# A change to a kernel

A Trainium2 kernel in raw Bass. Each change is traced through the code before it is run; then its result is given, and at the end why.

## The inputs

From the reference program:

~~~python
kernel_name = 'mk_gps_d2_gnn_r16_b4cb25'
~~~

The reference program's inputs, by name, type and shape:

~~~text
x: float32 [6250, 256]
src: int32 [106250]
dst: int32 [106250]
L0_gnn_W: float32 [256, 8, 32]
L0_gnn_att_src: float32 [8, 32]
L0_gnn_att_dst: float32 [8, 32]
L0_gnn_bias: float32 [256]
L0_mix_Wqkv: float32 [768, 256]
L0_mix_ln1_g: float32 [256]
L0_mix_ln1_b: float32 [256]
L0_mix_W1: float32 [256, 256]
L0_mix_b1: float32 [256]
L0_mix_W2: float32 [256, 256]
L0_mix_b2: float32 [256]
L0_mix_ln2_g: float32 [256]
L0_mix_ln2_b: float32 [256]
L0_ffn_router_w: float32 [8, 256]
L0_ffn_w1: float32 [8, 256, 256]
L0_ffn_b1: float32 [8, 256]
L0_ffn_w2: float32 [8, 256, 256]
L0_ffn_b2: float32 [8, 256]
L1_gnn_W1: float32 [4, 64, 256]
L1_gnn_a1: float32 [4, 128]
L1_gnn_W2: float32 [256, 256]
L1_gnn_a2: float32 [512]
L1_mix_W_qkv: float32 [256, 768]
L1_mix_b_qkv: float32 [768]
L1_mix_W_out: float32 [256, 256]
L1_mix_b_out: float32 [256]
L1_ffn_W1: float32 [256, 1024]
L1_ffn_b1: float32 [1024]
L1_ffn_Wg: float32 [1024, 8]
L1_ffn_bg: float32 [8]
L1_ffn_Wd: float32 [8, 1024, 256]
L1_ffn_bd: float32 [8, 256]
~~~

## The kernel

This version passes the check below. Parts that the changes do not touch are left out, as marked.

~~~python
from contextlib import ExitStack
import numpy as np
import concourse.bass as bass
from concourse import mybir
F32 = mybir.dt.float32
I32 = mybir.dt.int32
U32 = mybir.dt.uint32
BF16 = mybir.dt.bfloat16
ALU = mybir.AluOpType
ACT = mybir.ActivationFunctionType
AX = mybir.AxisListType
N = 6250
NB = 49
NP = NB * 128
LAST = N - 48 * 128
E = 106250
NT = 832
NS = NT + 48
NSP = 896
NW = 37
BIG = 1e30
ENGINES = ("sync", "scalar", "vector", "tensor", "gpsimd")
class Queues:
    def __init__(self, nc, ctx):
        self.nc, self.ctx = nc, ctx
        self.q = {e: [] for e in ENGINES}
        self.n_sems = 0
        self.sem = {}
        self.count = {}
        self.dmas = []
        self.phase("p")
    def new_sem(self, name):
        self.n_sems += 1
        return self.ctx.enter_context(self.nc.semaphore(f"{name}_{self.n_sems}"))
    def phase(self, name, engines=ENGINES):
        for e in engines:
            self.sem[e] = self.new_sem(f"{name}_{e}")
            self.count[e] = 0
    def op(self, eng, fns, *waits):
        if not isinstance(fns, (list, tuple)):
            fns = [fns]
        self.count[eng] += 1
        self.q[eng].append(([w for w in waits if w], fns, self.sem[eng], 1))
        return (self.sem[eng], self.count[eng])
    def free(self, eng, fn):
        self.q[eng].append(([], [fn], None, 0))
    def last(self, eng):
        return (self.sem[eng], self.count[eng]) if self.count[eng] else None
    def dma(self, eng, slot, fn, *waits):
        slot.n += 16
        self.q[eng].append(([w for w in waits if w], [fn], slot.sem, 16))
        return (slot.sem, slot.n)
    def barrier(self, name, *slots, pool=True):
        engines = ENGINES if pool else ENGINES[:-1]
        marks = [self.last(e) for e in engines] + [(s.sem, s.n) for s in slots if s.n]
        for e in engines:
            self.q[e].append(([m for m in marks if m], [], None, 0))
        self.phase(name, engines)
    def play(self, eng, e):
        seen = {}
        for waits, fns, sem, inc in self.q[eng]:
            for s, v in waits:
                if seen.get(id(s), 0) < v:
                    e.wait_ge(s, v)
                    seen[id(s)] = v
            for f in fns:
                r = f(e)
            if inc:
                r.then_inc(sem, inc)
class Slot:
    def __init__(self, Q, name):
        self.sem, self.n = Q.new_sem(name), 0
class Ring:
    def __init__(self, aps):
        self.aps, self.i = aps, 0
        self.freed = [() for _ in aps]
    def get(self):
        k = self.i % len(self.aps)
        self.i += 1
        assert self.freed[k] is not None, "a buffer is still in use"
        w, self.freed[k] = self.freed[k], None
        return k, self.aps[k], w
    def free(self, k, *tokens):
        self.freed[k] = tokens
def pipeline(gens):
    gens, live = list(gens), []
    while gens or live:
        if gens:
            live.append(gens.pop(0))
        for g in list(live):
            try:
                next(g)
            except StopIteration:
                live.remove(g)
class Arena:
    def __init__(self, t, size):
        self.t, self.size, self.at = t, size, 0
    def reset(self, at=0):
        self.at = at
    def take(self, *shape, dt=F32):
        n = int(np.prod(shape))
        words = n if dt in (F32, I32, U32) else (n + 1) // 2
        words += words % 2
        assert self.at + words <= self.size, (self.at, words, self.size)
        v = self.t[:, self.at:self.at + words]
        self.at += words
        if dt != F32:
            v = v.bitcast(dt)
        v = v[:, 0:n]
        if len(shape) == 2:
            v = v.rearrange("p (a b) -> p a b", b=shape[1])
        elif len(shape) == 3:
            v = v.rearrange("p (a b c) -> p a b c", b=shape[1], c=shape[2])
        return v
def program(nc, A, out, debug=None):
    ctx = ExitStack()
    with ctx:
        def sb(name, shape, dt=F32):
            return ctx.enter_context(nc.sbuf_tensor(name, shape, dt))
        Q = Queues(nc, ctx)
        op, dma = Q.op, Q.dma
        X = sb("X", [128, NB, 256])
        ART = sb("AR", [128, 33500])
        AR = Arena(ART, 33500)
        ident = sb("ident", [128, 128])
        iota_n = sb("iota_n", [128, 128])
        iota8 = sb("iota8", [128, 8])
# ... lines 128 to 130 left out
        REL = sb("REL", [128, NSP])
        SRCI = sb("SRCI", [128, NSP], I32)
        HI = sb("HI", [128, NSP])
        WORDS = sb("WORDS", [1, NW], I32)
        iota_p = sb("iota_p", [128, 1])
        ADS = sb("ADS", [128, NB * 8])
        ASS = sb("ASS", [128, NB])
        AD3 = sb("AD3", [128, NB * 32], BF16)
        AS3 = [sb(f"AS3_{i}", [128, NB], BF16) for i in range(3)]
        FAX = sb("FAX", [128, 392])
        rows4 = sb("rows4", [1, 4, 128])
        MV = sb("MV", [128, NB, 2])
        RS = sb("RS", [128, NB])
        BN = sb("BN", [128, 8, 6])
        banks = [ctx.enter_context(nc.psum_tensor(f"ps{i}", [128, 512], F32)) for i in range(8)]
        def scratch(name, shape, dt=F32):
            return nc.dram_tensor(name, shape, dt, kind="Internal").ap()
# ... lines 148 to 153 left out
        D_h = scratch("D_h", (NP, 256))
# ... lines 155 to 159 left out
        slots = [Slot(Q, f"d{i}") for i in range(12)]
        wslots = [Slot(Q, f"w{i}") for i in range(4)]
# ... lines 162 to 164 left out
        ARK = sb("ARK", [128, 256])
        O0 = sb("O0", [128, NB])
        gslots = [Slot(Q, f"g{i}") for i in range(12)]
        def copy_act(o, i):
            return lambda e: e.activation(o, i, ACT.Copy)
        def tt(o, a, b, f):
            return lambda e: e.tensor_tensor(o, a, b, f)
        def ts(o, a, s1, s2, f1, f2=None):
            if f2 is None:
                return lambda e: e.tensor_scalar(o, a, s1, None, f1)
            return lambda e: e.tensor_scalar(o, a, s1, s2, f1, f2)
        def stt(o, a, s, b, f1, f2):
            return lambda e: e.scalar_tensor_tensor(out=o, in0=a, scalar=s, in1=b, op0=f1, op1=f2)
        def rcp(o, i):
            return lambda e: e.reciprocal(o, i)
        def top8(o, i):
            return lambda e: e.max(o, i)
        def top8_at(o, v, i):
            return lambda e: e.max_index(o, v, i)
        def gelu(o, i, b):
            return lambda e: e.activation(o, i, ACT.Gelu, bias=b)
        def cp(o, i):
            return lambda e: e.tensor_copy(o, i)
        def mm(o, l, r, start=True, stop=True):
            return lambda e: e.matmul(o, l, r, start=start, stop=stop)
        def tr(o, i, k=128):
            return lambda e: e.transpose(o, i, ident[0:k, 0:k])
        def chain(*fns):
            t = None
            for f in fns:
                t = op("vector", f, Q.last("vector"))
            return t
        class Loader:
            def __init__(self):
                self.toks = []
            def load(self, o, i):
                s = slots[len(self.toks) % len(slots)]
                self.toks.append(dma("sync", s, lambda e: e.dma_start(o, i), (s.sem, s.n) if s.n else None))
                return self.toks[-1]
        L = Loader()
# ... lines 205 to 303 left out
        def stats():
            for b in range(NB):
                op("vector", (lambda b: lambda e: e.bn_stats(BN[:, b % 8, :], X[:, b, :]))(b), Q.last("vector"))
                op("vector", (lambda b: lambda e: e.bn_aggr(MV[:, b, :], BN[:, b % 8, :]))(b), Q.last("vector"))
        def rstd():
            a = op("scalar", lambda e: e.activation(RS[:, :], MV[:, :, 1], ACT.Sqrt, bias=eps[:, 0:1]), Q.last("vector"))
            return op("vector", lambda e: e.reciprocal(RS[:, :], RS[:, :]), a)
        def ring(n, *shape):
            return Ring([AR.take(*shape) for _ in range(n)])
        def xn_of(o, b):
            return ts(o, X[:, b, :], MV[:, b, 0:1], RS[:, b:b + 1], ALU.subtract, ALU.mult)
        def transposed(src_of, dstT, r_x, r_ps, *w):
            toks = [None] * NB
            def one(b):
                k, xt, fw = r_x.get()
                v = op("vector", src_of(b, xt), *fw, *w)
                yield
                kp, ps, fp = r_ps.get()
                pe = op("tensor", [tr(ps[:, 0:128], xt[:, 0:128]), tr(ps[:, 128:256], xt[:, 128:256])], v, *fp)
                r_x.free(k, pe)
                yield
                a = op("scalar", copy_act(dstT[:, :, 128 * b:128 * b + 128], ps[:, 0:256].rearrange("p (k t) -> p k t", k=2)), pe)
                r_ps.free(kp, a)
                toks[b] = a
            pipeline(one(b) for b in range(NB))
            return toks
        def att_columns(WA, base, W_view, a_src, a_dst, H, L):
            D = 256 // H
            tmp = AR.take(256)
            wb = AR.take(2, 256)
            t = [L.load(wb[:, 0, :], a_src.partition_broadcast(128)), L.load(wb[:, 1, :], a_dst.partition_broadcast(128))]
            r = None
            for k in range(2):
                for n in range(2):
                    op("vector", tt(tmp[:, :], W_view[:, k, 0:256], wb[:, n, :], ALU.mult), *L.toks, Q.last("vector"))
                    r = chain((lambda k, n: lambda e: e.tensor_reduce(WA[:, k, base + n * H:base + (n + 1) * H], tmp[:, :].rearrange("p (h d) -> p h d", h=H), AX.X, ALU.add))(k, n))
            return r
        def tables(XT, toks, WA, H, D_row, D_as, ADS, r_o, r_ps, wslots, *w):
            def one(b):
                kp, ps, fp = r_ps.get()
                pe = op("tensor", [mm(ps[:, 0:256 + 2 * H], XT[:, k, 128 * b:128 * b + 128], WA[:, k, 0:256 + 2 * H], k == 0, k == 1) for k in range(2)], toks[b], *w, *fp)
                yield
                ko, o, fo = r_o.get()
                a = op("scalar", [copy_act(o[:, 0:256 + H], ps[:, 0:256 + H]), copy_act(ADS[:, b * H:b * H + H], ps[:, 256 + H:256 + 2 * H])], pe, *fo)
                r_ps.free(kp, a)
                yield
                s = wslots[b % len(wslots)]
                rows = slice(128 * b, 128 * b + 128)
                t = [dma("sync", s, lambda e: e.dma_start(D_row[rows, :], o[:, 0:256]), a),
                     dma("sync", s, lambda e: e.dma_start(D_as[rows, :], o[:, 256:256 + H]), a)]
                r_o.free(ko, t[-1])
            pipeline(one(b) for b in range(NB))
        def ln_tile(src, dst, g, bb, sm, *w):
            op("vector", lambda e: e.bn_stats(sm[:, 0:6], src), *w, Q.last("vector"))
            v = chain(lambda e: e.bn_aggr(sm[:, 6:8], sm[:, 0:6]))
            yield v
            a = op("scalar", lambda e: e.activation(sm[:, 8:9], sm[:, 7:8], ACT.Sqrt, bias=eps[:, 0:1]), v)
            yield a
            op("vector", lambda e: e.reciprocal(sm[:, 9:10], sm[:, 8:9]), a)
            v = chain(ts(dst, src, sm[:, 6:7], sm[:, 9:10], ALU.subtract, ALU.mult),
                      tt(dst, dst, g, ALU.mult), tt(dst, dst, bb, ALU.add))
            yield v
# ... lines 366 to 386 left out
        EDGE = ART[:, 26332:33500]
        def split3(x, parts, tmp, *w):
            v = op("vector", cp(parts[0], x), *w)
            v = chain(tt(tmp, x, parts[0], ALU.subtract), cp(parts[1], tmp), tt(tmp, tmp, parts[1], ALU.subtract), cp(parts[2], tmp))
            return v
        def place(H, C, J, s):
            return EDGE[:, (s % J * C + s // J) * H:(s % J * C + s // J + 1) * H]
        def gather_scores(H, C, J, D_as):
            toks = []
            for n in range(NSP):
                s = n % C * J + n // C
                g = gslots[n % 12]
                t = dma("gpsimd", g, (lambda s: lambda e: e.indirect_dma_start(
                    out=place(H, C, J, s), out_offset=None, in_=D_as,
                    in_offset=bass.IndirectOffsetOnAxis(ap=SRCI[:, s:s + 1], axis=0)))(s), (g.sem, g.n) if g.n else None)
                toks.append(t)
            return toks
        def onehots(D_t, r_b, r_t, slot0, use, count=NSP // 8):
            def one(q):
                kb, rb, fb = r_b.get()
                sl = slots[slot0 + q % len(r_b.aps)]
                w = dma("sync", sl, lambda e: e.dma_start(rb, D_t[8 * q:8 * q + 8, :].rearrange("s e -> (s e)").partition_broadcast(128)), *fb, (sl.sem, sl.n))
                yield
                kt, st, ft = r_t.get()
                v = op("vector", ts(st, rb, iota_p[:, 0:1], None, ALU.is_equal), w, *ft)
                r_b.free(kb, v)
                yield
                for i in range(8):
                    pe = use(8 * q + i, st[:, 128 * i:128 * i + 128], v)
                r_t.free(kt, pe)
            pipeline(one(q) for q in range(count))
        BY_ROW = 432
        def gnn(H, C, J, slope, D_row, name, gathered):
            W = J * 128
            assert C * H == 128 and C * J == NSP
            YW = 256 + H
            TS = {8: 32, 4: 16, 1: 4}[H]
            AR.reset()
            SC = AR.take(7168)
            B2 = AR.take(7170)
            ADV = SC[:, 0:NSP * H] if H > 1 else SC[:, 1024:1024 + NSP]
            FA = AR.take(7168, dt=BF16)
            FB = AR.take(7168, dt=BF16)
            r_b = Ring([AR.take(1024, dt=BF16) for _ in range(5)])
            r_t = Ring([AR.take(1024, dt=BF16) for _ in range(4)])
            SC, B2w, FA, FB = SC[:, 0:W], B2[:, 0:W], FA[:, 0:W], FB[:, 0:W]
            B1 = EDGE[:, 0:W]
# ... lines 434 to 438 left out
            KW = B2[:, 0:W + 2]
# ... lines 440 to 450 left out
            ASV = None
            if H == 1:
                ASV = SC
# ... lines 454 to 456 left out
                def use(s, st, v):
                    if s % 8 == 0:
                        box["k"], box["ps"], box["w"] = r_p.get()
                    ps = box["ps"]
                    pe = op("tensor", [mm(ps[:, 49 * (s % 8):49 * (s % 8) + 49], st, AS3[n][:, :], n == 0, n == 2) for n in range(3)], v, *box["w"])
                    if s % 8 == 7:
                        op("vector", tt(mk[:, :].rearrange("p (s b) -> p s b", b=49), iota_n[:, 0:49].unsqueeze(1).to_broadcast([128, 8, 49]),
                                        HI[:, s - 7:s + 1].unsqueeze(2).to_broadcast([128, 8, 49]), ALU.is_equal), Q.last("vector"))
                        op("vector", tt(mk[:, :], mk[:, :], ps[:, 0:392], ALU.mult), pe, Q.last("vector"))
                        v = chain((lambda s: lambda e: e.tensor_reduce(ASV[:, s - 7:s + 1], mk[:, :].rearrange("p (s b) -> p s b", b=49), AX.X, ALU.add))(s))
                        r_p.free(box["k"], v)
                    return pe
# ... lines 469 to 477 left out
            PER = 112 // H
# ... lines 479 to 486 left out
                def f(e):
                    return e.matmul(ps[:, 3 * H * i:3 * H * i + 3 * H], st, AD3[:, bass.ds(box[0], 3 * H)] if s < NS else AD3[:, 48 * TS:48 * TS + 3 * H],
                                    start=True, stop=True)
# ... lines 490 to 514 left out
            def segscan(o, x, F, rev):
                d = (lambda ap: ap[:, ::-1]) if rev else (lambda ap: ap)
                end = 0 if rev else W - 1
                scan = lambda init: (lambda e: e.tensor_tensor_scan(d(o), d(F), d(x), init, ALU.add, ALU.max))
                v = chain(lambda e: e.tensor_reduce(sm[:, 1:2], F, AX.X, ALU.min))
                op("vector", scan(-BIG), v, Q.last("scalar"))
                v = chain(cp(sm[:, 0:1], o[:, end:end + 1]))
                pe = op("tensor", [tr(banks[7][0:1, 0:128], sm[:, 0:1]), tr(banks[7][0:1, 128:256], sm[:, 1:2])], v)
                r = lambda i: row[0:1, i, :]
                op("vector", [cp(r(0).rearrange("p (h c) -> p h c", h=H), banks[7][0:1, 0:128].rearrange("p (c h) -> p h c", h=H)),
# ... lines 525 to 527 left out
                ch = r(3).rearrange("p (c h) -> p h c", h=H)
                v = chain(lambda e: e.tensor_tensor_scan(d(r(2)), d(r(1)), d(r(0)), -BIG, ALU.add, ALU.max),
                          cp(ch[:, :, 0:C - 1], hc[:, :, 1:C]) if rev else cp(ch[:, :, 1:C], hc[:, :, 0:C - 1]))
                pe = op("tensor", mm(banks[7][:, 256:257], row[0:1, 3, :], ones[0:1, 0:1]), v)
                op("vector", cp(sm[:, 2:3], banks[7][:, 256:257]), pe)
                return chain(scan(sm[:, 2:3]))
            segscan(B1, SC, FA, False)
            segscan(B2w, B1, FB, True)
            v = chain(tt(SC, SC, B2w, ALU.subtract))
            a = op("scalar", lambda e: e.activation(SC, SC, ACT.Exp), v)
            for j0 in range(0, J, 4):
                nj = min(4, J - j0)
                kp, ps, fp = rp.get()
                pe = op("tensor", [tr(ps[:, 128 * i:128 * i + 128], SC[:, 128 * (j0 + i):128 * (j0 + i) + 128]) for i in range(nj)], a, *fp)
                a2 = op("scalar", copy_act(E1[:, 128 * j0:128 * (j0 + nj)], ps[:, 0:128 * nj]), pe)
                rp.free(kp, a2)
            Q.barrier(name + "b", *slots, *gslots)
            AR.reset()
            Yf = AR.take(NB * YW)
            G = ring(10, YW if H == 1 else 256)
            M = ring(4, YW)
            S = ring(4, 128)
            rp = Ring(banks[0:8])
            if H == 1:
                op("vector", [(lambda g: lambda e: e.memset(g[:, 256:257], 1.0))(g) for g in G.aps])
            filled = Q.last("vector")
            state = {"y": op("vector", lambda e: e.memset(Yf, 0.0))}
            def step(s):
                kg, gt, fg = G.get()
                sl = gslots[s % 10]
                gk = dma("gpsimd", sl, lambda e: e.indirect_dma_start(
                    out=gt[:, 0:256], out_offset=None, in_=D_row,
                    in_offset=bass.IndirectOffsetOnAxis(ap=SRCI[:, s:s + 1], axis=0)), *fg)
                for _ in range(6):
# ... lines 562 to 564 left out
                if H == 1:
                    w = v = op("vector", ts(st[:, :], iota_n[:, :], REL[:, s:s + 1], ee, ALU.is_equal, ALU.mult), *fS)
                    mt, w = gt, gk
                else:
                    kM, mt, fM = M.get()
                    op("vector", ts(st[:, :], iota_n[:, :], REL[:, s:s + 1], None, ALU.is_equal), *fS)
                    w = op("scalar", copy_act(mt[:, 256:YW], ee), *fM)
                    v = op("vector", tt(mt[:, 0:256].rearrange("p (h d) -> p h d", h=H), gt[:, :].rearrange("p (h d) -> p h d", h=H),
                                            ee.unsqueeze(2).to_broadcast([128, H, 256 // H]), ALU.mult), gk, *fM)
# ... lines 574 to 585 left out
                def add(e):
                    o = Yf[:, bass.ds(box[0], YW)]
                    return e.tensor_tensor(o, ps[:, 0:YW], o, ALU.add)
# ... lines 589 to 592 left out
            Y = Yf.rearrange("p (b n) -> p b n", b=NB)
# ... lines 594 to 602 left out
        XT = AR.take(2, NP)
        WA = AR.take(2, 272)
# ... lines 605 to 609 left out
        KVB = AR.take(2, 132)
        L = Loader()
# ... lines 612 to 620 left out
        rp = Ring(banks[0:4])
        toks = transposed(lambda b, o: xn_of(o, b), XT, ring(3, 256), rp, Q.last("vector"))
        tables(XT, toks, WA, 8, D_h, D_as8, ADS, ring(4, 272), rp, wslots, wa)
        Q.barrier("mix0a", *slots, *wslots)
        gathered = gather_scores(8, 16, 56, D_as8)
# ... lines 626 to 628 left out
        rp = Ring(banks[0:4])
        acc = []
        def kv_tile(b):
            K = 128 if b < 48 else LAST
# ... lines 633 to 650 left out
        pipeline(kv_tile(b) for b in range(NB))
# ... lines 652 to 656 left out
        groups = [(4 * g, 4) for g in range(12)] + [(48, 1)]
# ... lines 658 to 665 left out
        rp = Ring(banks[0:8])
        def mix0_group(b0, nb):
            w = 128 * nb
            kq, qt, fq = rq.get()
# ... lines 670 to 723 left out
            sms = []
            for i in range(nb):
                k1, x1 = x1s[i]
                kp, ps, fp = rp.get()
                pe = op("tensor", [mm(ps[:, 0:256], hT[:, k, 128 * i:128 * i + 128], W2[:, k, :], k == 0, k == 1) for k in range(2)], a2, *fp)
                op("vector", tt(x1[:, :], x1[:, :], bcs[:, 2, :], ALU.add), a)
                v = op("vector", tt(x1[:, :], x1[:, :], ps[:, 0:256], ALU.add), pe, Q.last("vector"))
                rp.free(kp, v)
                ks, sm, fs = rsm.get()
                gen = ln_tile(x1[:, :], x1[:, :], bcs[:, 3, :], bcs[:, 4, :], sm, v, *fs)
                next(gen)
                sms.append((ks, gen))
            rhT.free(kh, pe)
            for _, g in sms:
                next(g)
            for i, (ks, g) in enumerate(sms):
                k1, x1 = x1s[i]
                v = next(g)
                rsm.free(ks, v)
                v = chain(tt(X[:, b0 + i, :], X[:, b0 + i, :], x1[:, :], ALU.add))
                r1.free(k1, v)
        for b0, nb in groups:
            mix0_group(b0, nb)
        Q.barrier("gnn0", pool=False)
        Y = gnn(8, 16, 56, 0.2, D_h, "g0", gathered)
        AR.reset(NB * 264)
        bg = AR.take(256)
        L = Loader()
        t = L.load(bg[:, :], A["L0_gnn_bias"].partition_broadcast(128))
        for b in range(NB):
            op("vector", tt(Y[:, b, :], Y[:, b, :], bg[:, :], ALU.add), t)
            chain(stt(X[:, b, :], Y[:, b, :], 0.0, X[:, b, :], ALU.max, ALU.add))
        v = Q.last("vector")
        if debug is not None and debug == 0:
            return finish(nc, ctx, Q, X, out, slots)
        stats()
        Q.barrier("ffn0", *slots)
        rstd()
        AR.reset()
        RW = AR.take(2, 8)
        W1e, W2e = ring(3, 2, 256), ring(3, 2, 256)
        b1e = AR.take(8, 2)
        b2e = AR.take(256)
        XT = AR.take(2, NP)
        OUT = AR.take(4, 256)
        L = Loader()
        L.load(RW[:, :, :], A["routerT"].rearrange("(k p) n -> p k n", p=128))
        L.load(b1e[:, :, :], A["L0_ffn_b1"].rearrange("e (k p) -> p e k", p=128))
        L.load(b2e[0:8, :], A["L0_ffn_b2"])
        rx = ring(3, 256)
        rp = Ring(banks[0:8])
        toks = transposed(lambda b, o: xn_of(o, b), XT, rx, rp, Q.last("vector"))
        sm = ring(4, 64)
        COMB = AR.take(NB, 8)
        ct = AR.take(2, 128)
        rc = Ring([ct[:, 0, :], ct[:, 1, :]])
        rh = ring(2, 2, 512)
        def softmax8(ps, s_, pe, *w):
            v = op("vector", lambda e: e.tensor_reduce(s_[:, 8:9], ps, AX.X, ALU.max), pe, *w)
            v = chain(ts(s_[:, 9:10], s_[:, 8:9], -1.0, None, ALU.mult))
            a = op("scalar", lambda e: e.activation(s_[:, 0:8], ps, ACT.Exp, bias=s_[:, 9:10], accum_out=s_[:, 10:11]), v)
            op("vector", lambda e: e.reciprocal(s_[:, 11:12], s_[:, 10:11]), a)
            return chain(ts(s_[:, 0:8], s_[:, 0:8], s_[:, 11:12], None, ALU.mult)), a
        def route(b):
            kp, ps, fp = rp.get()
            pe = op("tensor", [mm(ps[:, 0:8], XT[:, k, 128 * b:128 * b + 128], RW[:, k, :], k == 0, k == 1) for k in range(2)], toks[b], *L.toks, *fp)
            yield
            k, s_, fs = sm.get()
            v, a = softmax8(ps[:, 0:8], s_, pe, *fs)
            rp.free(kp, a)
            yield
            iu = s_[:, 24:32].bitcast(U32)
            v = chain(top8(s_[:, 16:24], s_[:, 0:8]), top8_at(iu, s_[:, 16:24], s_[:, 0:8]),
                      cp(s_[:, 32:40], iu), tt(s_[:, 40:41], s_[:, 16:17], s_[:, 17:18], ALU.add),
                      ts(s_[:, 40:41], s_[:, 40:41], 1e-12, None, ALU.max),
                      lambda e: e.reciprocal(s_[:, 41:42], s_[:, 40:41]),
                      ts(s_[:, 42:44], s_[:, 16:18], s_[:, 41:42], None, ALU.mult),
                      ts(s_[:, 48:56], iota8[:, :], s_[:, 32:33], s_[:, 42:43], ALU.is_equal, ALU.mult),
                      ts(s_[:, 56:64], iota8[:, :], s_[:, 33:34], s_[:, 43:44], ALU.is_equal, ALU.mult),
                      tt(COMB[:, b, :], s_[:, 48:56], s_[:, 56:64], ALU.add))
            sm.free(k, v)
        pipeline(route(b) for b in range(NB))
        Q.barrier("ffn0b", *slots)
        rp = Ring(banks[0:8])
        def base(b):
            kp, ps, fp = rp.get()
            pe = op("tensor", tr(ps[0:8, 0:128], COMB[:, b, :]), *fp)
            yield
            kc, c_, fc = rc.get()
            a = op("scalar", copy_act(c_[0:8, :], ps[0:8, 0:128]), pe, *fc)
            rp.free(kp, a)
            kp, ps, fp = rp.get()
            pe = op("tensor", mm(ps[:, 0:256], c_[0:8, :], b2e[0:8, :]), a, *fp)
            rc.free(kc, pe)
            yield
            kx, x_, fx = rx.get()
            v = op("vector", xn_of(x_[:, :], b), *fx)
            op("vector", tt(x_[:, :], x_[:, :], ps[:, 0:256], ALU.add), pe, v)
            v = chain(tt(X[:, b, :], X[:, b, :], x_[:, :], ALU.add))
            rp.free(kp, v)
            rx.free(kx, v)
        pipeline(base(b) for b in range(NB))
        Q.barrier("ffn0c")
        rp = Ring(banks[0:8])
        for e_ in range(8):
            k1, w1, f1 = W1e.get()
            k2, w2, f2 = W2e.get()
            s1, s2 = wslots[e_ % 2], wslots[2 + e_ % 2]
            t1 = dma("sync", s1, (lambda e_, w1: lambda e: e.dma_start(w1[:, :, :], A["L0_ffn_w1"][e_].rearrange("(k p) n -> p k n", p=128)))(e_, w1), *f1, (s1.sem, s1.n))
            t2 = dma("sync", s2, (lambda e_, w2: lambda e: e.dma_start(w2[:, :, :], A["L0_ffn_w2"][e_].rearrange("(k p) n -> p k n", p=128)))(e_, w2), *f2, (s2.sem, s2.n))
            def group(b0, nb, e_=e_, w1=w1, w2=w2, t1=t1, t2=t2):
                w = 128 * nb
                kh, h, fh = rh.get()
                for m in range(2):
                    kp, ps, fp = rp.get()
                    pe = op("tensor", [mm(ps[:, 0:w], w1[:, k, 128 * m:128 * m + 128], XT[:, k, 128 * b0:128 * b0 + w], k == 0, k == 1) for k in range(2)], t1, *fp)
                    a = op("scalar", (lambda m, ps: lambda e: e.activation(h[:, m, 0:w], ps[:, 0:w], ACT.Gelu, bias=b1e[:, e_, m:m + 1]))(m, ps), pe, *fh)
                    rp.free(kp, a)
                yield
                for i in range(nb):
                    b = b0 + i
                    kp, ps, fp = rp.get()
                    pe = op("tensor", [mm(ps[:, 0:256], h[:, k, 128 * i:128 * i + 128], w2[:, k, :], k == 0, k == 1) for k in range(2)], a, t2, *fp)
                    v = op("vector", stt(X[:, b, :], ps[:, 0:256], COMB[:, b, e_:e_ + 1], X[:, b, :], ALU.mult, ALU.add), pe)
                    rp.free(kp, v)
                rh.free(kh, pe)
            pipeline(group(b0, nb) for b0, nb in groups)
            W1e.free(k1, Q.last("tensor"))
            W2e.free(k2, Q.last("tensor"))
        v = Q.last("vector")
        if debug is not None and debug == 1:
            return finish(nc, ctx, Q, X, out, slots)
        Q.op("vector", lambda e: e.memset(BN[:, 0, 0:1], 0.0), v)
        stats()
        Q.barrier("t1", *wslots)
        rstd()
        AR.reset()
        XT = AR.take(2, NP)
        WA = AR.take(2, 264)
# ... lines 863 to 866 left out
        L = Loader()
# ... lines 868 to 872 left out
        KV = AR.take(2, 256)
        mark = AR.at
        wa = att_columns(WA, 256, WA, A["ga_s1"], A["ga_d1"], 4, L)
        rp = Ring(banks[0:4])
        toks = transposed(lambda b, o: xn_of(o, b), XT, ring(3, 256), rp, Q.last("vector"))
        tables(XT, toks, WA, 4, D_z, D_as4, ADS, ring(4, 264), rp, wslots, wa)
        Q.barrier("mix1a", *slots, *wslots)
        gathered = gather_scores(4, 32, 28, D_as4)
        AR.reset(mark)
        rp = Ring(banks[0:4])
# ... lines 883 to 885 left out
        def centered_square(kv, sq, sm, v, b):
            v = op("vector", lambda e: e.tensor_reduce(sm[:, 0:1], kv[:, 0:256], AX.X, ALU.add), v)
            v = chain(ts(sm[:, 0:1], sm[:, 0:1], -1.0 / 256, None, ALU.mult))
            a = op("scalar", lambda e: e.activation(sq[:, 0:256], kv[:, 0:256], ACT.Square, bias=sm[:, 0:1], accum_out=sm[:, 1:2]), v)
            op("vector", ts(sm[:, 2:3], sm[:, 1:2], 1e-7, None, ALU.add), a)
            return chain(lambda e: e.reciprocal(sm[:, 3:4], sm[:, 2:3]), ts(sq[:, 0:256], sq[:, 0:256], sm[:, 3:4], None, ALU.mult))
        def kv1(b):
            K = 128 if b < 48 else LAST
# ... lines 894 to 910 left out
        pipeline(kv1(b) for b in range(NB))
# ... lines 912 to 919 left out
        rp = Ring(banks[0:8])
# ... lines 921 to 969 left out
        pipeline(out1(b) for b in range(NB))
        Q.barrier("gnn1", pool=False)
        Y = gnn(4, 32, 28, 0.01, D_z, "g1", gathered)
        AR.reset(NB * 260)
        WA = AR.take(2, 258)
        L = Loader()
        L.load(WA[:, :, 0:256], A["gW2T"].rearrange("(k p) n -> p k n", p=128))
        wa = att_columns(WA, 256, WA, A["ga_s2"], A["ga_d2"], 1, L)
        t1 = ring(3, 256)
        t2 = ring(3, 256)
        tT = ring(3, 2, 128)
        ro = ring(4, 258)
        rp = Ring(banks[0:8])
# ... lines 983 to 1010 left out
        pipeline(z2_tile(b) for b in range(NB))
        Q.barrier("gnn2", *slots, *wslots)
        Y = gnn(1, 128, 7, 0.01, D_z2, "g2", ())
# ... lines 1014 to 1018 left out
        stats()
        Q.barrier("ffn1")
        rstd()
        AR.reset()
        NE = NB + 7
        NG = NE // 4
# ... lines 1025 to 1030 left out
        L = Loader()
        L.load(W1[:, :, :], A["L1_ffn_W1"].rearrange("(k p) n -> p k n", p=128))
        L.load(Wg[:, :, :], A["L1_ffn_Wg"].rearrange("(m p) n -> p m n", p=128))
        L.load(b1[:, :], A["L1_ffn_b1"].rearrange("(m p) -> p m", p=128))
        L.load(bgc[0:8, 0:1], A["L1_ffn_bg"].unsqueeze(1))
        LD = [dma("sync", wslots[0], lambda e: e.dma_start(bd[0:1, :], A["L1_ffn_bd"].rearrange("e n -> (e n)").unsqueeze(0)), (wslots[0].sem, wslots[0].n))]
        wxt = dma("sync", wslots[1], lambda e: e.dma_start(D_xt[:, 0:256].rearrange("(b p) f -> p b f", p=128), X[:, :, :]), (wslots[1].sem, wslots[1].n))
        for e_ in range(8):
            LD.append(dma("sync", wslots[2 + e_ % 2], (lambda e_: lambda e: e.dma_start(Wd[:, :, 256 * e_:256 * e_ + 256], A["L1_ffn_Wd"][e_].rearrange("(m p) n -> p m n", p=128)))(e_),
                          (wslots[2 + e_ % 2].sem, wslots[2 + e_ % 2].n)))
        mark = AR.at
        rxt = ring(2, 2, 512)
        rH = ring(1, 8, 512)
        rx = ring(3, 256)
        rl = ring(2, 512)
        rs = ring(3, 4, 32)
        aux = AR.take(NB, 4)
        rp = Ring(banks[0:8])
        op("vector", [cp(aux[:, :, 0], MV[:, :, 0]), cp(aux[:, :, 1], RS[:, :])], Q.last("vector"))
        def route1(b0, nb):
            w = 128 * nb
            kX, xt, fX = rxt.get()
            for i in range(nb):
                k, x_, fx = rx.get()
                v = op("vector", xn_of(x_[:, :], b0 + i), *fx)
                kp, ps, fp = rp.get()
                pe = op("tensor", [tr(ps[:, 0:128], x_[:, 0:128]), tr(ps[:, 128:256], x_[:, 128:256])], v, *fp)
                rx.free(k, pe)
                a = op("scalar", copy_act(xt[:, :, 128 * i:128 * i + 128], ps[:, 0:256].rearrange("p (k t) -> p k t", k=2)), pe, *fX)
                rp.free(kp, a)
            yield
            kH, h, fH = rH.get()
            for m in range(8):
                kp, ps, fp = rp.get()
                pe = op("tensor", [mm(ps[:, 0:w], W1[:, k, 128 * m:128 * m + 128], xt[:, k, 0:w], k == 0, k == 1) for k in range(2)], a, *L.toks, *fp)
                a2 = op("scalar", gelu(h[:, m, 0:w], ps[:, 0:w], b1[:, m:m + 1]), pe, *fH)
                rp.free(kp, a2)
            rxt.free(kX, pe)
            kp, ps, fp = rp.get()
            pe = op("tensor", [mm(ps[0:8, 0:w], Wg[:, m, :], h[:, m, 0:w], m == 0, m == 7) for m in range(8)], a2, *fp)
# ... lines 1071 to 1094 left out
        pipeline(route1(b0, nb) for b0, nb in groups)
# ... lines 1096 to 1099 left out
        O, PF, BS = AR.take(NB, 8), AR.take(NB, 8), AR.take(8, NB)
        CUM, TE = AR.take(8 * NB), AR.take(8, NB)
# ... lines 1102 to 1111 left out
        IDG = AR.take(NE, dt=I32)
        assert AR.at <= 33500
        wpw = dma("sync", slots[0], lambda e: e.dma_start(pw1[0:1, :], A["pow2"][0:72].unsqueeze(0)), (slots[0].sem, slots[0].n))
        IT = dict(allow_small_or_imprecise_dtypes=True)
# ... lines 1116 to 1119 left out
        EI = aux[:, :, 3]
# ... lines 1121 to 1140 left out
        END = CUM[:, :].rearrange("p (e b) -> p e b", b=NB)[:, 0:7, NB - 1]
# ... lines 1142 to 1173 left out
        XA = Arena(X[:, :, :].rearrange("p b f -> p (b f)"), NB * 256)
        rG = Ring([XA.take(260) for _ in range(12)])
        rO = Ring([XA.take(256) for _ in range(8)])
        rx = Ring([XA.take(256) for _ in range(4)])
        rc = Ring([XA.take(2) for _ in range(12)])
        rH = Ring([AR.take(8, 512), XA.take(8, 512)])
        rxt = ring(2, 2, 512)
        orow1 = AR.take(128)
        vo = op("vector", lambda e: e.memset(orow1[:, :], 1.0))
        rp = Ring(banks[0:8])
# ... lines 1184 to 1218 left out
                def bias_mm(e, ps=ps, box=box):
                    return e.matmul(ps[:, 0:256], orow1[0:1, :], bd[0:1, bass.ds(box[0], 256)], start=True, stop=False)
                def e_mm(m, i=i, ps=ps, box=box):
                    return lambda e: e.matmul(ps[:, 0:256], h[:, m, 128 * i:128 * i + 128], Wd[:, m, bass.ds(box[0], 256)], start=False, stop=(m == 7))
# ... lines 1223 to 1237 left out
        pipeline(ffn1(q) for q in range(NG))
        Q.barrier("end", *oslot8)
        finish(nc, ctx, Q, X, out, None)
def finish(nc, ctx, Q, X, out, slots):
    s = slots[0] if slots else None
    v = Q.last("vector")
    if s:
      Q.dma("sync", s, lambda e: e.dma_start(out[0:6144, :].rearrange("(b p) f -> p b f", p=128), X[:, 0:48, :]), v, (s.sem, s.n))
    if s:
      t = Q.dma("sync", slots[1], lambda e: e.dma_start(out[6144:N, :], X[0:LAST, 48, :]), v, (slots[1].sem, slots[1].n))
      Q.q["sync"].append(([t, (s.sem, s.n)], [], None, 0))
    ctx.enter_context(nc.allow_non_contiguous_dma(reason="short columns of tables"))
    block = ctx.enter_context(nc.Block())
    @block.sync
    def _(e):
        Q.play("sync", e)
    @block.scalar
    def _(e):
        Q.play("scalar", e)
    @block.vector
    def _(e):
        Q.play("vector", e)
    @block.tensor
    def _(e):
        Q.play("tensor", e)
    @block.gpsimd
    def _(e):
        Q.play("gpsimd", e)
def kernel(debug=None, **inputs):
# ... lines 1267 to 1271 left out
    w1 = x["L1_gnn_W1"]
# ... lines 1273 to 1290 left out
    for k, v in arrays.items():
        v = _np.ascontiguousarray(v)
        fed[f"in_{k}"] = v
        args[k] = nc.dram_tensor(f"in_{k}", v.shape, _mybir.dt.from_np(v.dtype), kind="ExternalInput").ap()
    out = nc.dram_tensor("out_0", (N, 256), _mybir.dt.float32, kind="ExternalOutput").ap()
# ... lines 1296 to 1299 left out
~~~

## The check

Each version is built for the chip and then run in the instruction-level simulator with its race detector on. The run must end, and the outputs must be finite and agree with the reference within bounds. A version can fail by a data race, a semaphore race, a deadlock, NaN or inf, wrong values, a read of memory that it has not written, or a refusal by the build. The simulator fills memory that was never written with NaN and refuses most reads of bytes that still belong to an earlier tile. The race detector takes semaphore waits and drains, with what follows from them, as order. Queue order serves between TensorE's matmuls and transposes, except in the row-tile case below; on another engine it does not order a compute instruction's write after an earlier compute instruction's read, whatever the distance. It also counts as data races, when nothing orders them, two engines on one PSUM bank and 32-partition quadrant, reads included; two matmuls from different row tiles of one tiling mode into one bank and quadrant; and two Pool instructions in which different Q7 cores both read or both write the same 16 partitions, the cores being counted from each operand's start partition. A wait on an engine's compute instruction covers its earlier compute instructions. Most reads of SBUF or PSUM bytes last written under another tensor's name are refused, padding included.

## Change 1, to the kernel above

~~~diff
--- before.py
+++ after.py
@@ -415,8 +415,8 @@
                     pe = use(8 * q + i, st[:, 128 * i:128 * i + 128], v)
                 r_t.free(kt, pe)
             pipeline(one(q) for q in range(count))
-        BY_ROW = 432
-        def gnn(H, C, J, slope, D_row, name, gathered):
+        BY_ROW = 544
+        def gnn(H, C, J, slope, D_row, name, gathered, ahead=None):
             W = J * 128
             assert C * H == 128 and C * J == NSP
             YW = 256 + H
@@ -542,6 +542,8 @@
                 a2 = op("scalar", copy_act(E1[:, 128 * j0:128 * (j0 + nj)], ps[:, 0:128 * nj]), pe)
                 rp.free(kp, a2)
             Q.barrier(name + "b", *slots, *gslots)
+            if ahead:
+                ahead()
             AR.reset()
             Yf = AR.take(NB * YW)
             G = ring(10, YW if H == 1 else 256)
@@ -745,7 +747,15 @@
         for b0, nb in groups:
             mix0_group(b0, nb)
         Q.barrier("gnn0", pool=False)
-        Y = gnn(8, 16, 56, 0.2, D_h, "g0", gathered)
+        WH = ART[:, 17500:25692].rearrange("p (w e k n) -> p w e k n", w=2, e=8, k=2)
+        EW = []
+        def ahead0():
+            for i, n in enumerate(("L0_ffn_w1", "L0_ffn_w2")):
+                for q in range(2):
+                    sl = wslots[2 * i + q]
+                    EW.append(dma("sync", sl, (lambda i, q, n: lambda e: e.dma_start(
+                        WH[:, i, 4 * q:4 * q + 4], A[n][4 * q:4 * q + 4].rearrange("e (k p) n -> p e k n", p=128)))(i, q, n), (sl.sem, sl.n)))
+        Y = gnn(8, 16, 56, 0.2, D_h, "g0", gathered, ahead0)
         AR.reset(NB * 264)
         bg = AR.take(256)
         L = Loader()
@@ -758,98 +768,125 @@
             return finish(nc, ctx, Q, X, out, slots)
         stats()
         Q.barrier("ffn0", *slots)
-        rstd()
+        rs_tok = rstd()
         AR.reset()
         RW = AR.take(2, 8)
-        W1e, W2e = ring(3, 2, 256), ring(3, 2, 256)
         b1e = AR.take(8, 2)
         b2e = AR.take(256)
-        XT = AR.take(2, NP)
-        OUT = AR.take(4, 256)
+        COMB = AR.take(NB, 8)
+        rx = ring(4, 256)
+        rxt = ring(2, 2, 512)
+        rh = ring(2, 2, 512)
+        sm = ring(2, 4, 64)
+        rc = ring(2, 512)
+        assert AR.at <= 17500
         L = Loader()
         L.load(RW[:, :, :], A["routerT"].rearrange("(k p) n -> p k n", p=128))
         L.load(b1e[:, :, :], A["L0_ffn_b1"].rearrange("e (k p) -> p e k", p=128))
         L.load(b2e[0:8, :], A["L0_ffn_b2"])
-        rx = ring(3, 256)
-        rp = Ring(banks[0:8])
-        toks = transposed(lambda b, o: xn_of(o, b), XT, rx, rp, Q.last("vector"))
-        sm = ring(4, 64)
-        COMB = AR.take(NB, 8)
-        ct = AR.take(2, 128)
-        rc = Ring([ct[:, 0, :], ct[:, 1, :]])
-        rh = ring(2, 2, 512)
-        def softmax8(ps, s_, pe, *w):
-            v = op("vector", lambda e: e.tensor_reduce(s_[:, 8:9], ps, AX.X, ALU.max), pe, *w)
-            v = chain(ts(s_[:, 9:10], s_[:, 8:9], -1.0, None, ALU.mult))
-            a = op("scalar", lambda e: e.activation(s_[:, 0:8], ps, ACT.Exp, bias=s_[:, 9:10], accum_out=s_[:, 10:11]), v)
-            op("vector", lambda e: e.reciprocal(s_[:, 11:12], s_[:, 10:11]), a)
-            return chain(ts(s_[:, 0:8], s_[:, 0:8], s_[:, 11:12], None, ALU.mult)), a
-        def route(b):
-            kp, ps, fp = rp.get()
-            pe = op("tensor", [mm(ps[:, 0:8], XT[:, k, 128 * b:128 * b + 128], RW[:, k, :], k == 0, k == 1) for k in range(2)], toks[b], *L.toks, *fp)
-            yield
-            k, s_, fs = sm.get()
-            v, a = softmax8(ps[:, 0:8], s_, pe, *fs)
-            rp.free(kp, a)
-            yield
-            iu = s_[:, 24:32].bitcast(U32)
-            v = chain(top8(s_[:, 16:24], s_[:, 0:8]), top8_at(iu, s_[:, 16:24], s_[:, 0:8]),
-                      cp(s_[:, 32:40], iu), tt(s_[:, 40:41], s_[:, 16:17], s_[:, 17:18], ALU.add),
-                      ts(s_[:, 40:41], s_[:, 40:41], 1e-12, None, ALU.max),
-                      lambda e: e.reciprocal(s_[:, 41:42], s_[:, 40:41]),
-                      ts(s_[:, 42:44], s_[:, 16:18], s_[:, 41:42], None, ALU.mult),
-                      ts(s_[:, 48:56], iota8[:, :], s_[:, 32:33], s_[:, 42:43], ALU.is_equal, ALU.mult),
-                      ts(s_[:, 56:64], iota8[:, :], s_[:, 33:34], s_[:, 43:44], ALU.is_equal, ALU.mult),
-                      tt(COMB[:, b, :], s_[:, 48:56], s_[:, 56:64], ALU.add))
-            sm.free(k, v)
-        pipeline(route(b) for b in range(NB))
-        Q.barrier("ffn0b", *slots)
-        rp = Ring(banks[0:8])
-        def base(b):
-            kp, ps, fp = rp.get()
-            pe = op("tensor", tr(ps[0:8, 0:128], COMB[:, b, :]), *fp)
-            yield
+        rf = Ring(banks[0:2])
+        rp = Ring(banks[2:8])
+        front_of, x_of = {}, {}
+        def front(b0, nb):
+            kX, xt, fX = rxt.get()
+            pairs = [range(i, min(i + 2, nb)) for i in range(0, nb, 2)]
+            ts_ = []
+            for pr in pairs:
+                kp, ps, fp = rf.get()
+                for i in pr:
+                    b = b0 + i
+                    k, x_, fx = rx.get()
+                    v = op("vector", xn_of(x_[:, :], b), rs_tok, *fx)
+                    pe = op("tensor", [tr(ps[:, 256 * (i % 2) + 128 * j:256 * (i % 2) + 128 * j + 128], x_[:, 128 * j:128 * j + 128]) for j in range(2)], v, *fp)
+                    v = op("vector", tt(X[:, b, :], X[:, b, :], x_[:, :], ALU.add), v)
+                    rx.free(k, v, pe)
+                    x_of[b] = v
+                ts_.append((kp, ps, pe))
+            front_of[b0] = (kX, xt, None)
+            yield
+            for pr, (kp, ps, pe) in zip(pairs, ts_):
+                n = len(pr)
+                c = slice(128 * pr[0], 128 * pr[0] + 128 * n)
+                v = op("scalar", copy_act(xt[:, :, c].rearrange("p k (i t) -> p i k t", t=128), ps[:, 0:256 * n].rearrange("p (i k t) -> p i k t", k=2, t=128)), pe, *fX)
+                rf.free(kp, v)
+            front_of[b0] = (kX, xt, v)
+            yield
+            kp, ps, fp = rf.get()
+            pe = op("tensor", [mm(ps[:, 8 * i:8 * i + 8], xt[:, k, 128 * i:128 * i + 128], RW[:, k, :], k == 0, k == 1)
+                               for i in range(nb) for k in range(2)], v, *L.toks, *fp)
+            yield
+            ks, s_, fs = sm.get()
+            lt = s_[:, 0, 0:8 * nb].rearrange("p (t e) -> p t e", e=8)
+            top = s_[:, 1, 0:8 * nb].rearrange("p (t e) -> p t e", e=8)
+            iu = s_[:, 2, :].bitcast(U32)[:, 0:8 * nb].rearrange("p (t e) -> p t e", e=8)
+            fi = s_[:, 3, 0:8 * nb].rearrange("p (t e) -> p t e", e=8)
+            q = lambda n: s_[:, 3, 32 + 4 * n:32 + 4 * n + nb]
+            bc = lambda a: a.unsqueeze(2).to_broadcast([128, nb, 8])
+            i8 = iota8[:, :].unsqueeze(1).to_broadcast([128, nb, 8])
+            op("vector", cp(lt, ps[:, 0:8 * nb].rearrange("p (t e) -> p t e", e=8)), pe, *fs)
+            v = chain(lambda e: e.tensor_reduce(q(0), lt, AX.X, ALU.max), tt(lt, lt, bc(q(0)), ALU.subtract))
+            rf.free(kp, v)
+            a = op("scalar", lambda e: e.activation(lt, lt, ACT.Exp), v)
+            yield
+            op("vector", lambda e: e.tensor_reduce(q(1), lt, AX.X, ALU.add), a)
+            v = chain(rcp(q(2), q(1)), tt(lt, lt, bc(q(2)), ALU.mult))
+            v = op("vector", [top8(top[:, i, :], lt[:, i, :]) for i in range(nb)], v)
+            v = op("vector", [top8_at(iu[:, i, :], top[:, i, :], lt[:, i, :]) for i in range(nb)], v)
+            C = COMB[:, b0:b0 + nb, :]
+            v = chain(cp(fi, iu), tt(q(3), top[:, :, 0], top[:, :, 1], ALU.add), ts(q(3), q(3), 1e-12, None, ALU.max), rcp(q(4), q(3)),
+                      tt(top[:, :, 0], top[:, :, 0], q(4), ALU.mult), tt(top[:, :, 1], top[:, :, 1], q(4), ALU.mult),
+                      tt(C, i8, bc(fi[:, :, 0]), ALU.is_equal), tt(C, C, bc(top[:, :, 0]), ALU.mult),
+                      tt(lt, i8, bc(fi[:, :, 1]), ALU.is_equal), tt(lt, lt, bc(top[:, :, 1]), ALU.mult), tt(C, C, lt, ALU.add))
+            sm.free(ks, v)
+            yield
+            kp, ps, fp = rf.get()
+            pe = op("tensor", [tr(ps[0:8, 128 * i:128 * i + 128], COMB[:, b0 + i, :]) for i in range(nb)], v, *fp)
             kc, c_, fc = rc.get()
-            a = op("scalar", copy_act(c_[0:8, :], ps[0:8, 0:128]), pe, *fc)
-            rp.free(kp, a)
-            kp, ps, fp = rp.get()
-            pe = op("tensor", mm(ps[:, 0:256], c_[0:8, :], b2e[0:8, :]), a, *fp)
+            a = op("scalar", copy_act(c_[0:8, 0:128 * nb], ps[0:8, 0:128 * nb]), pe, *fc)
+            rf.free(kp, a)
+            yield
+            ts_ = []
+            for pr in pairs:
+                kp, ps, fp = rf.get()
+                pe = op("tensor", [mm(ps[:, 256 * (i % 2):256 * (i % 2) + 256], c_[0:8, 128 * i:128 * i + 128], b2e[0:8, :]) for i in pr], a, *fp)
+                ts_.append((kp, ps, pe))
             rc.free(kc, pe)
             yield
-            kx, x_, fx = rx.get()
-            v = op("vector", xn_of(x_[:, :], b), *fx)
-            op("vector", tt(x_[:, :], x_[:, :], ps[:, 0:256], ALU.add), pe, v)
-            v = chain(tt(X[:, b, :], X[:, b, :], x_[:, :], ALU.add))
-            rp.free(kp, v)
-            rx.free(kx, v)
-        pipeline(base(b) for b in range(NB))
-        Q.barrier("ffn0c")
-        rp = Ring(banks[0:8])
-        for e_ in range(8):
-            k1, w1, f1 = W1e.get()
-            k2, w2, f2 = W2e.get()
-            s1, s2 = wslots[e_ % 2], wslots[2 + e_ % 2]
-            t1 = dma("sync", s1, (lambda e_, w1: lambda e: e.dma_start(w1[:, :, :], A["L0_ffn_w1"][e_].rearrange("(k p) n -> p k n", p=128)))(e_, w1), *f1, (s1.sem, s1.n))
-            t2 = dma("sync", s2, (lambda e_, w2: lambda e: e.dma_start(w2[:, :, :], A["L0_ffn_w2"][e_].rearrange("(k p) n -> p k n", p=128)))(e_, w2), *f2, (s2.sem, s2.n))
-            def group(b0, nb, e_=e_, w1=w1, w2=w2, t1=t1, t2=t2):
-                w = 128 * nb
-                kh, h, fh = rh.get()
-                for m in range(2):
-                    kp, ps, fp = rp.get()
-                    pe = op("tensor", [mm(ps[:, 0:w], w1[:, k, 128 * m:128 * m + 128], XT[:, k, 128 * b0:128 * b0 + w], k == 0, k == 1) for k in range(2)], t1, *fp)
-                    a = op("scalar", (lambda m, ps: lambda e: e.activation(h[:, m, 0:w], ps[:, 0:w], ACT.Gelu, bias=b1e[:, e_, m:m + 1]))(m, ps), pe, *fh)
-                    rp.free(kp, a)
-                yield
-                for i in range(nb):
-                    b = b0 + i
-                    kp, ps, fp = rp.get()
-                    pe = op("tensor", [mm(ps[:, 0:256], h[:, k, 128 * i:128 * i + 128], w2[:, k, :], k == 0, k == 1) for k in range(2)], a, t2, *fp)
-                    v = op("vector", stt(X[:, b, :], ps[:, 0:256], COMB[:, b, e_:e_ + 1], X[:, b, :], ALU.mult, ALU.add), pe)
-                    rp.free(kp, v)
-                rh.free(kh, pe)
-            pipeline(group(b0, nb) for b0, nb in groups)
-            W1e.free(k1, Q.last("tensor"))
-            W2e.free(k2, Q.last("tensor"))
+            for pr, (kp, ps, pe) in zip(pairs, ts_):
+                b, n = b0 + pr[0], len(pr)
+                v1 = op("vector", tt(X[:, b:b + n, :], X[:, b:b + n, :], ps[:, 0:256 * n].rearrange("p (i f) -> p i f", f=256), ALU.add), pe, *[x_of[b + i] for i in range(n)])
+                rf.free(kp, v1)
+                for i in range(n):
+                    x_of[b + i] = v1
+        def expert(b0, nb, e_):
+            w = 128 * nb
+            kX, xt, vx = front_of[b0]
+            kh, h, fh = rh.get()
+            for m in range(2):
+                kp, ps, fp = rp.get()
+                pe = op("tensor", [mm(ps[:, 0:w], WH[:, 0, e_, k, 128 * m:128 * m + 128], xt[:, k, 0:w], k == 0, k == 1) for k in range(2)], *EW, vx, *fp)
+                a = op("scalar", gelu(h[:, m, 0:w], ps[:, 0:w], b1e[:, e_, m:m + 1]), pe, *fh)
+                rp.free(kp, a)
+            if e_ == 7:
+                rxt.free(kX, pe)
+            yield
+            yield
+            for i in range(nb):
+                b = b0 + i
+                kp, ps, fp = rp.get()
+                pe = op("tensor", [mm(ps[:, 0:256], h[:, k, 128 * i:128 * i + 128], WH[:, 1, e_, k, :], k == 0, k == 1) for k in range(2)], a, *fp)
+                v = op("vector", stt(X[:, b, :], ps[:, 0:256], COMB[:, b, e_:e_ + 1], X[:, b, :], ALU.mult, ALU.add), pe, x_of[b])
+                x_of[b] = v
+                rp.free(kp, v)
+            rh.free(kh, pe)
+        pipeline([front(*groups[0])])
+        order = []
+        for g, (b0, nb) in enumerate(groups):
+            for e_ in range(8):
+                if e_ == 0 and g + 1 < len(groups):
+                    order.append(front(*groups[g + 1]))
+                order.append(expert(b0, nb, e_))
+        pipeline(order)
         v = Q.last("vector")
         if debug is not None and debug == 1:
             return finish(nc, ctx, Q, X, out, slots)
@@ -1040,7 +1077,7 @@
                           (wslots[2 + e_ % 2].sem, wslots[2 + e_ % 2].n)))
         mark = AR.at
         rxt = ring(2, 2, 512)
-        rH = ring(1, 8, 512)
+        rH = ring(2, 8, 512)
         rx = ring(3, 256)
         rl = ring(2, 512)
         rs = ring(3, 4, 32)
~~~

### Trace

1. Hunks in order.
 - `BY_ROW` goes from 432 to 544, and `gnn` gains `ahead`.
 - `ahead()` is called after barrier `name+"b"`, before `AR.reset()`.
 - `WH` is a view of `ART[:, 17500:25692]`. `ahead0` issues four sync DMAs on `wslots[0..3]`, and `EW` holds their tokens.
 - The L0 FFN is rewritten: rings `rx`(4), `rxt`(2), `rh`(2), `sm`(2), `rc`(2); PSUM `rf`=banks 0-1, `rp`=banks 2-7; generators `front` and `expert`. Barriers `ffn0b` and `ffn0c` go.
 - `rH` in L1 routing goes from 1 to 2 buffers.

2. `BY_ROW`: both values are multiples of 8 and below NSP=896. Every use is in left-out lines, so nothing printed turns on it.

3. `WH` shape: 2\*8\*2\*256 = 8192 = 25692-17500. Destination `WH[:, i, 4q:4q+4]` is [128,4,2,256], and the source `"e (k p) n -> p e k n"` is the same shape. The last dim is contiguous in 1 KiB runs. Source e step 65536 is twice k step 32768. Legal. The lambda binds i, q and n by argument.

4. Does anything still use 17500..25692 when these DMAs land? In phase one FA, FB, `r_b` and `r_t` occupy it: SC 7168, B2 to 14338, FA to 17922, FB to 21506, `r_b` to 24066, `r_t` to 26114. `Q.barrier(name + "b", *slots, *gslots)` makes sync wait on every engine's last mark and on the DMA slots, so those accesses are over. Phase two's printed takes, H=8: Yf 49\*264=12936, G 2560 to 15496, M 1056 to 16552, S 512 to 17064, which is below 17500. `E1` is placed in left-out lines. It has to lie clear of 0..17064 in the old code too, and EDGE at 26332 is the printed region free at that point (B1 is dead after the second scan). WH ends at 25692, so it does not touch EDGE. After `gnn`, `bg` reaches 13192. The printed lines close this.

5. Semaphores of the DMAs: each uses its own `wslots` entry and waits on (sl.sem, sl.n) before its own +16. No two in flight share one. The next printed users come after `Q.barrier("t1", *wslots)`. No mixed increments.

6. FFN0 arena: RW 16, b1e to 32, b2e to 288, COMB to 680, rx to 1704, rxt to 3752, rh to 5800, sm to 6312, rc to 7336. The assert against 17500 holds. Y's old bytes lie here, but `Q.barrier("ffn0", *slots)` precedes every load and write.

7. Schedule. `front` has seven yields, so eight ticks. Group 0's front runs alone to its end. Then front(g+1) starts at tick t and experts 0..7 of g at t+1..t+8. The next front starts at t+9, so two fronts never overlap, and front(g+1) ends at t+7, before its expert 0 at t+10. Is `front_of` still None for an expert? No: the tuple with `v` is stored on the second tick.

8. Ring asserts.
 - `rf` for nb=4: two gets, both freed on tick 2. Bank 0 is got on tick 3 and freed on tick 4. Bank 1 is got and freed on tick 6. Both are got on tick 7 and freed on tick 8. Six gets keep the parity; the last group (nb=1) makes four. Each get finds a freed bank.
 - `rxt`: front(2) needs buffer 0. Expert 7 of group 0 frees it in its first stage, one tick earlier. Front(1) takes fresh buffer 1.
 - `rh`: expert k gets at T and frees at T+2. Expert k+2 gets at T+2, but `for g in list(live)` steps the older one first, so the free comes first.
 - `rp`: every get is freed before the next.
 All waits name operations already emitted, so no cycle can form.

9. Front tick 1: `xn_of` waits on `rs_tok` and *fx, the transposes wait on v and *fp, and X+=x_ waits on v. `rx.free(k, v, pe)` covers both readers. For i=2,3 the columns are 256\*(i%2), inside the bank. The ScalarE copy waits on the pair's last `pe`, which covers the first tile, and on *fX. Its patterns are p,i,k,t on both sides with equal counts. Bank 0 is read while TensorE may write bank 1: different banks.

10. Router matmul: each i is a k=0, k=1 pair issued together, in columns 8i..8i+8. A later start clears bits, but the earlier group is complete. The Trainium skill's PSUM page says only bits are cleared, not data. The same closes the transposes sharing a bank on tick 6 and the bias matmuls on tick 7.

11. Softmax and top-2: `cp(lt, ps)` waits on pe and *fs. Reduce and subtract are chained. Exp waits on v, and the sum waits on a. The `max` list waits on the normalised lt, and `max_index` waits on the last max, which covers all four. `q(4)` ends at column 52 of 64. iu is written before `cp(fi, iu)`. Is any scratch cell read unwritten for nb=1? All slices use nb, so only written cells are read. The lambdas close over q and lt, which this generator never rebinds. COMB becomes onehot1\*w1+onehot2\*w2, as before.

12. The bias path: transposes wait on COMB's v, the copy waits on pe and *fc, and the K=8 matmul waits on a. The X addition waits on pe and x_of for each tile. `x_of` then becomes v1.

13. Expert: layer one waits on *EW, vx and *fp. Does Gelu read `b1e` before its load? It has no direct L.toks wait, but group 0's router matmul waited on *L.toks, and Gelu's pe is later on TensorE, so the wait covers it. Writing h waits on *fh. Layer two waits on a, the second Gelu. `stt` waits on pe and x_of[b]. For expert 0 that is v1, later than COMB's writes; for later experts it is the prior stt. Nothing is unordered.

14. Removed barriers: what did they order? L's slots (now through the router matmul), PSUM reassignment (now disjoint rings) and X/COMB (now tokens). Afterwards the BN memset waits on the last vector mark, `stats` is chained, and barrier `t1` orders reuse of the arena and WH. `RS` is rewritten only after it.

15. `rH` in L1. The base takes are in left-out lines. From their uses: W1 2048, Wg 64, b1 8, bgc about 2, bd 2048, Wd 16384, about 20554. After mark: rxt 2048, rH 8192, rx 768, rl 1024, rs 384, aux 196, which is 12612. Sum 33166 words = 132664 bytes against 33500 words = 134000 bytes. It fits by about 334 words.

16. Then `O, PF, BS` need more. They fit only if left-out lines 1096 to 1099 reset the arena. `mark = AR.at` exists for such a reset, and the later rH 4096 plus rxt 2048 would need one even in the old code, though possibly further down. After a reset to mark, aux now sits at about 32970, farther from the new takes than its former 28874. The printed lines show no failure here, but this remains the open point.

17. Weighing: no data race, deadlock or wrong value was found in the rewritten FFN. The riskiest new access is the early weight load into 17500..25692, closed by barrier `g0b` and, as far as printed, by phase two's takes ending at 17064. What remains is an arena assert after route1 if the reset comes later than expected, plus the unseen use of `BY_ROW`. The forecast is a pass.

Verdict before the run: it passes the check (chance of passing: 79 in 100).

### Result

The version passed the check.

## Why change 1 passed

A near version failed with a data race:

~~~text
RaceCondition: Single-core race (core 0)
READ(RS) without proper synchronization with prior op WRITE(RS) which is DVE instruction #4571, but this READ is only synchronized with DVE instructions through #4570.
Prior Instruction I-27475 : DVE Reciprocal wait:S[ffn0_scalar_71]>=1 out=[dt.float32@RS_set:[[49, 128], [1, 49]]] in=[dt.float32@RS_set:[[49, 128], [1, 49]]]  update:S[ffn0_vector_72]++1
[cut]
~~~

From that version to this one:

~~~diff
--- before.py
+++ after.py
@@ -769,5 +769,5 @@
         stats()
         Q.barrier("ffn0", *slots)
-        rstd()
+        rs_tok = rstd()
         AR.reset()
         RW = AR.take(2, 8)
@@ -797,5 +797,5 @@
                     b = b0 + i
                     k, x_, fx = rx.get()
-                    v = op("vector", xn_of(x_[:, :], b), *fx)
+                    v = op("vector", xn_of(x_[:, :], b), rs_tok, *fx)
                     pe = op("tensor", [tr(ps[:, 256 * (i % 2) + 128 * j:256 * (i % 2) + 128 * j + 128], x_[:, 128 * j:128 * j + 128]) for j in range(2)], v, *fp)
                     v = op("vector", tt(X[:, b, :], X[:, b, :], x_[:, :], ALU.add), v)
~~~

The easiest place to break is the first `xn_of` in `front`. It reads `RS[:, b:b + 1]` as a per-partition scalar on VectorE, right after `rstd()` rewrites `RS` on the same engine. In the passing kernel `transposed(..., rx, rp, Q.last("vector"))` handed the reciprocal's token to every `xn_of` that it issued. The rewrite removes that call. For the first tile `*fx` is empty because the `rx` ring is fresh, so `rs_tok` is the only wait that carries the token.

The near version differs only in `rs_tok = rstd()` and `rs_tok, *fx`. Its message names `DVE Reciprocal` on `RS`, instruction #4571, with the read synchronized only through #4570. The reading operation is not named; it is likely the first `xn_of`.

The rule comes from the check: waits and drains count as order. The message applies it to a VectorE write, and `xn_of`, the read that the repair guards, is on VectorE too. The Trainium skill's VectorE page agrees: a `[P,1]` statistic read by the next op as its scalar, with no semaphore, came back stale on trn2. This kernel's chip behaviour is not run.

The other risks close as well. The `WH` loads follow the `name + "b"` barrier, each on its own semaphore. `*EW` guards the weights, `x_of` orders the updates of `X`, and the `rf` and `rp` banks are disjoint.

The trace in hindsight. The forecast was right. Step 9 decided it by noting that "`xn_of` waits on `rs_tok` and *fx", but it did not say why the token matters. Step 14 lists what the removed barriers ordered and omits the `Q.last("vector")` wait that went with `transposed`. Step 4 is false in "The printed lines close this": the definition of `E1` is left out, and its place in `EDGE` was inferred. Steps 15 and 16 rested on left-out takes and a left-out reset. The pass settles that the arena asserts hold, that `BY_ROW` at 544 does no harm in the check, and that `E1` and the early loads do not collide there. The other sums recount correctly for the printed takes.

To carry over. When a rewrite drops a helper that received a token as an argument, list that token with the removed waits and find the new wait before the first read. On VectorE, a freshly written per-partition scalar needs a wait or an explicit drain before it is read, even when writer and reader share the queue.
